# A change to a kernel

A Trainium2 kernel in raw Bass. Each change is traced through the code before it is run; then its result is given, and at the end why.

## The kernel

This version passes the check below.

~~~python
from contextlib import ExitStack
import numpy as np
import concourse.bass as bass
from concourse import mybir
P = 128
FIELDS = 40
D = 64
BATCH = 512
COUPLES = FIELDS // 2
TILES = COUPLES * COUPLES
DENSE = 16
SLOT_TILES = 2
SLOTS = TILES // SLOT_TILES
GROUP_TILES = 4
GROUPS = TILES // GROUP_TILES
GROUP_SLOTS = GROUP_TILES // SLOT_TILES
CHUNK_TILES = 8
CHUNKS = TILES // CHUNK_TILES
CHUNK_SLOTS = CHUNK_TILES // SLOT_TILES
CHUNK_COLS = CHUNK_TILES * P
Z_TILES = 64
Z_COUNT = -(-TILES // Z_TILES)
Z_GROUPS = Z_TILES // GROUP_TILES
QUAD = 32
DENSE_ROW = 3 * QUAD
H1, H2 = 512, 256
H1_TILES, H2_TILES = H1 // P, H2 // P
BATCH_TILES = BATCH // P
GATHER_RING = 4
PARTNER_RING = 4
RAW_RING = 3
SPLIT_RING = 4
U_RING = 2
PROD_RING = 4
T_RING = 2
Z_RING = 2
REDUCE_LAG = 4
LEAD_TILES = 6
LEAD_FROM = 7
GATHER_AHEAD = 2
VECTOR_CHUNKS = 12
F32 = mybir.dt.float32
F32R = mybir.dt.float32r
I32 = mybir.dt.int32
ALU = mybir.AluOpType
ACT = mybir.ActivationFunctionType
def couple_of(t):
    m = 0
    while (m + 1) * (m + 1) <= t:
        m += 1
    return m
def z_place(t):
    k, n = divmod(t, Z_TILES)
    groups = 4 if k < Z_COUNT - 1 else 3
    return k, n % groups, n // groups
def transposes_at(m):
    lead = LEAD_TILES if m >= LEAD_FROM else 0
    return max((m - 1) ** 2 if m else 0, m * m - lead)
def tower(nc, dense_t, ids, tables, w_pairs, w1, b1, w2, b2, w3, y):
    with ExitStack() as ctx:
        def sb(name, shape, dt=F32):
            return ctx.enter_context(nc.sbuf_tensor(name, shape, dt))
        def ps(name, shape):
            return ctx.enter_context(nc.psum_tensor(name, shape, F32))
        def sem(name):
            return ctx.enter_context(nc.semaphore(name))
        ids_sb = sb("ids_sb", [P, BATCH_TILES, FIELDS], I32)
        gathered = sb("gathered", [P, GATHER_RING, BATCH_TILES, 2 * D])
        partner = sb("partner", [P, PARTNER_RING, BATCH])
        mover = sb("mover", [P, FIELDS - 1, BATCH], F32R)
        w_raw = sb("w_raw", [P, RAW_RING, CHUNK_COLS])
        w_high = sb("w_high", [P, SPLIT_RING, CHUNK_COLS], F32R)
        w_low = sb("w_low", [P, SPLIT_RING, CHUNK_COLS], F32R)
        prod = sb("prod", [P, PROD_RING, SLOT_TILES, BATCH])
        z_sb = sb("z_sb", [P, Z_COUNT, BATCH])
        w1_sb = sb("w1_sb", [P, Z_COUNT, H1])
        w2_sb = sb("w2_sb", [P, H1_TILES, H2])
        w3_sb = sb("w3_sb", [P, H2_TILES])
        b1_sb = sb("b1_sb", [P, H1_TILES])
        b2_sb = sb("b2_sb", [P, H2_TILES])
        h1_sb = sb("h1_sb", [P, H1_TILES, BATCH])
        h2_sb = sb("h2_sb", [P, H2_TILES, BATCH])
        y_sb = sb("y_sb", [1, BATCH])
        identity = sb("identity", [P, P])
        selector = sb("selector", [P, 2 * QUAD - 2])
        u_ps = ps("u_ps", [P, U_RING * SLOT_TILES, BATCH])
        z_ps = ps("z_ps", [P, Z_RING, BATCH])
        t_ps = ps("t_ps", [P, T_RING, BATCH])
        last_z = (Z_COUNT - 1) % Z_RING
        h1_ps = [t_ps[:, 0, :], t_ps[:, 1, :], z_ps[:, 1 - last_z, :], u_ps[:, 0, :]]
        h2_ps = [u_ps[:, 1, :], u_ps[:, 2, :]]
        y_ps = u_ps[0:1, 3, :]
        ids_loaded = sem("ids_loaded")
        mlp_loaded = sem("mlp_loaded")
        dense_loaded = sem("dense_loaded")
        gather_landed = [sem(f"gather_landed{r}") for r in range(GATHER_RING)]
        w_loaded = [sem(f"w_loaded{r}") for r in range(RAW_RING)]
        identity_zeroed = sem("identity_zeroed")
        identity_ready = sem("identity_ready")
        selector_zeroed = sem("selector_zeroed")
        selector_ready = sem("selector_ready")
        dense_zeroed = sem("dense_zeroed")
        transposed = sem("transposed")
        partner_ready = sem("partner_ready")
        high_ready = sem("high_ready")
        low_ready = sem("low_ready")
        w_high_ready = sem("w_high_ready")
        w_low_vector = sem("w_low_vector")
        w_low_gpsimd = sem("w_low_gpsimd")
        u_ready = sem("u_ready")
        prod_ready = sem("prod_ready")
        sums_ready = sem("sums_ready")
        z_ready = sem("z_ready")
        h1_summed = sem("h1_summed")
        h1_ready = sem("h1_ready")
        h2_summed = sem("h2_summed")
        h2_ready = sem("h2_ready")
        y_summed = sem("y_summed")
        y_ready = sem("y_ready")
        y_stored = sem("y_stored")
        block = ctx.enter_context(nc.Block())
        def wait_low(eng, c):
            if c < VECTOR_CHUNKS:
                eng.wait_ge(w_low_vector, c + 1)
            else:
                eng.wait_ge(w_low_gpsimd, c - VECTOR_CHUNKS + 1)
        def slots_through_couple(m):
            return ((m + 1) ** 2 - 1) // SLOT_TILES + 1
        def chunk_at(c):
            return CHUNK_TILES * (c - SPLIT_RING + 1)
        split_steps = [(chunk_at(c), "split", c) for c in range(CHUNKS)]
        @block.sync
        def _(sp):
            sp.dma_start(ids_sb[:], ids.rearrange("(t p) f -> p t f", p=P)).then_inc(ids_loaded, 16)
            for c in range(CHUNKS):
                if c >= RAW_RING:
                    sp.wait_ge(w_high_ready, c - RAW_RING + 1)
                    wait_low(sp, c - RAW_RING)
                for half in range(2):
                    sp.dma_start(w_raw[half * D:(half + 1) * D, c % RAW_RING, :],
                                 w_pairs[c]).then_inc(w_loaded[c % RAW_RING], 16)
                if c == RAW_RING + 1:
                    sp.dma_start(w1_sb[:], w1.rearrange("k p n -> p k n")).then_inc(mlp_loaded, 16)
                    sp.dma_start(w2_sb[:], w2.rearrange("(k p) n -> p k n", p=P)).then_inc(mlp_loaded, 16)
                    sp.dma_start(w3_sb[:], w3).then_inc(mlp_loaded, 16)
                    sp.dma_start(b1_sb[:], b1).then_inc(mlp_loaded, 16)
                    sp.dma_start(b2_sb[:], b2).then_inc(mlp_loaded, 16)
                    sp.wait_ge(dense_zeroed, 1)
                    sp.dma_start(z_sb[DENSE_ROW:DENSE_ROW + DENSE, Z_COUNT - 1, :],
                                 dense_t).then_inc(dense_loaded, 16)
            sp.wait_ge(y_ready, 1)
            sp.dma_start(y.rearrange("b o -> o b"), y_sb[:]).then_inc(y_stored, 16)
            sp.wait_ge(y_stored, 16)
        @block.gpsimd
        def _(pool):
            def gather(m):
                if m >= GATHER_RING:
                    pool.wait_ge(transposed, m - GATHER_RING + 1)
                for f in range(2 * m, 2 * m + 2):
                    for bt in range(BATCH_TILES):
                        nc.gpsimd.indirect_dma_start(
                            out=gathered[:, m % GATHER_RING, bt, (f % 2) * D:(f % 2 + 1) * D],
                            out_offset=None,
                            in_=tables[f],
                            in_offset=bass.IndirectOffsetOnAxis(ap=ids_sb[:, bt, f:f + 1], axis=0),
                        ).then_inc(gather_landed[m % GATHER_RING], 16)
            def make_low(c):
                pool.wait_ge(w_high_ready, c + 1)
                nc.gpsimd.tensor_tensor(w_low[:, c % SPLIT_RING, :], w_raw[:, c % RAW_RING, :],
                                        w_high[:, c % SPLIT_RING, :].bitcast(F32),
                                        ALU.subtract).then_inc(w_low_gpsimd, 1)
            nc.gpsimd.memset(identity[:], 0.0).then_inc(identity_zeroed, 1)
            pool.wait_ge(identity_zeroed, 1)
            nc.gpsimd.affine_select(out=identity[:], in_=identity[:], compare_op=ALU.not_equal, fill=1.0,
                                    base=0, pattern=[[-1, P]], channel_multiplier=1).then_inc(identity_ready, 1)
            pool.wait_ge(ids_loaded, 16)
            steps = [(transposes_at(max(m - GATHER_AHEAD, 0)) - 1, "gather", m) for m in range(COUPLES)]
            steps += [s for s in split_steps if s[2] >= VECTOR_CHUNKS]
            for _, what, n in sorted(steps, key=lambda s: s[0]):
                if what == "gather":
                    gather(n)
                else:
                    make_low(n)
        @block.scalar
        def _(act):
            def make_high(c):
                act.wait_ge(w_loaded[c % RAW_RING], 32 * (c // RAW_RING + 1))
                if c >= SPLIT_RING:
                    act.wait_ge(u_ready, CHUNK_SLOTS * (c - SPLIT_RING + 1))
                nc.scalar.copy(w_high[:, c % SPLIT_RING, :], w_raw[:, c % RAW_RING, :]).then_inc(w_high_ready, 1)
            def take_couple(m):
                act.wait_ge(transposed, m + 1)
                if m >= PARTNER_RING:
                    act.wait_ge(prod_ready, slots_through_couple(m - PARTNER_RING))
                    act.wait_ge(low_ready, m - PARTNER_RING + 1)
                t = t_ps[:, m % T_RING, :]
                nc.scalar.copy(partner[:, m % PARTNER_RING, :], t).then_inc(partner_ready, 1)
                nc.scalar.copy(mover[0:D, 2 * m, :], t[0:D, :]).then_inc(high_ready, 1)
                if 2 * m + 1 < FIELDS - 1:
                    nc.scalar.copy(mover[D:P, 2 * m + 1, :], t[D:P, :]).then_inc(high_ready, 1)
            def take_z(k):
                act.wait_ge(sums_ready, min(Z_GROUPS * (k + 1), GROUPS))
                rows = P if k < Z_COUNT - 1 else DENSE_ROW
                nc.scalar.copy(z_sb[0:rows, k, :], z_ps[0:rows, k % Z_RING, :]).then_inc(z_ready, 1)
            steps = list(split_steps)
            steps += [(transposes_at(m) + 0.5, "couple", m) for m in range(COUPLES)]
            steps += [(Z_TILES * (k + 1) + SLOT_TILES * REDUCE_LAG, "z", k) for k in range(Z_COUNT - 1)]
            for _, what, n in sorted(steps, key=lambda s: s[0]):
                if what == "split":
                    make_high(n)
                elif what == "couple":
                    take_couple(n)
                else:
                    take_z(n)
            take_z(Z_COUNT - 1)
            act.wait_ge(mlp_loaded, 5 * 16)
            for n in range(H1_TILES):
                act.wait_ge(h1_summed, n + 1)
                nc.scalar.activation(h1_sb[:, n, :], h1_ps[n], ACT.Relu, bias=b1_sb[:, n:n + 1]).then_inc(h1_ready, 1)
            for n in range(H2_TILES):
                act.wait_ge(h2_summed, n + 1)
                nc.scalar.activation(h2_sb[:, n, :], h2_ps[n], ACT.Relu, bias=b2_sb[:, n:n + 1]).then_inc(h2_ready, 1)
            act.wait_ge(y_summed, 1)
            nc.scalar.copy(y_sb[:], y_ps).then_inc(y_ready, 1)
        @block.vector
        def _(dve):
            def multiply(s):
                first, last = (couple_of(t) for t in (SLOT_TILES * s, SLOT_TILES * s + 1))
                dve.wait_ge(partner_ready, last + 1)
                dve.wait_ge(u_ready, s + 1)
                if s >= PROD_RING:
                    dve.wait_ge(sums_ready, (s - PROD_RING) // GROUP_SLOTS + 1)
                r = first % PARTNER_RING
                if first == last:
                    by = partner[:, r, :].unsqueeze(1).to_broadcast([P, SLOT_TILES, BATCH])
                else:
                    by = partner[:, r:r + 2, :]
                u = SLOT_TILES * (s % U_RING)
                nc.vector.tensor_tensor(prod[:, s % PROD_RING, :, :], u_ps[:, u:u + SLOT_TILES, :], by,
                                        ALU.mult).then_inc(prod_ready, 1)
            def make_mover_low(m):
                dve.wait_ge(high_ready, min(2 * (m + 1), FIELDS - 1))
                raw = partner[:, m % PARTNER_RING, :]
                low = nc.vector.tensor_tensor(mover[D:P, 2 * m, :], raw[0:D, :],
                                              mover[0:D, 2 * m, :].bitcast(F32), ALU.subtract)
                if 2 * m + 1 < FIELDS - 1:
                    low = nc.vector.tensor_tensor(mover[0:D, 2 * m + 1, :], raw[D:P, :],
                                                  mover[D:P, 2 * m + 1, :].bitcast(F32), ALU.subtract)
                low.then_inc(low_ready, 1)
            def make_low(c):
                dve.wait_ge(w_high_ready, c + 1)
                nc.vector.tensor_tensor(w_low[:, c % SPLIT_RING, :], w_raw[:, c % RAW_RING, :],
                                        w_high[:, c % SPLIT_RING, :].bitcast(F32),
                                        ALU.subtract).then_inc(w_low_vector, 1)
            nc.vector.memset(selector[:], 0.0).then_inc(selector_zeroed, 1)
            dve.wait_ge(selector_zeroed, 1)
            for q in range(2):
                nc.vector.memset(selector[q * D:(q + 1) * D, QUAD - 2 + q:QUAD - 1 + q], 1.0).then_inc(selector_ready, 1)
            nc.vector.memset(z_sb[DENSE_ROW:P, Z_COUNT - 1, :], 0.0).then_inc(dense_zeroed, 1)
            steps = [s for s in split_steps if s[2] < VECTOR_CHUNKS]
            steps += [(transposes_at(m) + 0.6, "low", m) for m in range(COUPLES)]
            steps += [(SLOT_TILES * (s + 1), "multiply", s) for s in range(SLOTS)]
            for _, what, n in sorted(steps, key=lambda s: s[0]):
                if what == "split":
                    make_low(n)
                elif what == "low":
                    make_mover_low(n)
                else:
                    multiply(n)
        @block.tensor
        def _(pe):
            def transpose_couple(m):
                pe.wait_ge(gather_landed[m % GATHER_RING], 2 * BATCH_TILES * 16 * (m // GATHER_RING + 1))
                if m >= T_RING:
                    pe.wait_ge(high_ready, 2 * (m - T_RING + 1))
                for bt in range(BATCH_TILES):
                    last = nc.tensor.transpose(t_ps[:, m % T_RING, bt * P:(bt + 1) * P],
                                               gathered[:, m % GATHER_RING, bt, :], identity[:])
                last.then_inc(transposed, 1)
            def multiply(t):
                m = couple_of(t)
                i = t - m * m
                c, n = divmod(t, CHUNK_TILES)
                s, k = divmod(t, SLOT_TILES)
                if n == 0:
                    pe.wait_ge(w_high_ready, c + 1)
                    wait_low(pe, c)
                if i == 2 * m:
                    pe.wait_ge(low_ready, m + 1)
                if k == 0 and s >= U_RING:
                    pe.wait_ge(prod_ready, s - U_RING + 1)
                out = u_ps[:, SLOT_TILES * (s % U_RING) + k, :]
                cols = slice(n * P, (n + 1) * P)
                nc.tensor.matmul(out, w_high[:, c % SPLIT_RING, cols], mover[:, i, :], start=True, stop=False)
                last = nc.tensor.matmul(out, w_low[:, c % SPLIT_RING, cols], mover[:, i, :], start=False, stop=True)
                if k == SLOT_TILES - 1:
                    last.then_inc(u_ready, 1)
            def sum_group(g):
                pe.wait_ge(prod_ready, GROUP_SLOTS * (g + 1))
                for t in range(GROUP_TILES * g, GROUP_TILES * (g + 1)):
                    k, q, r = z_place(t)
                    if t % Z_TILES == 0 and k >= Z_RING:
                        pe.wait_ge(z_ready, k - Z_RING + 1)
                    final = r == z_rows[k, q] - 1
                    at = QUAD - 2 - 2 * r
                    last = nc.tensor.matmul(z_ps[QUAD * q:QUAD * (q + 1), k % Z_RING, :],
                                            selector[:, at:at + QUAD],
                                            prod[:, t // SLOT_TILES % PROD_RING, t % SLOT_TILES, :],
                                            start=(r == 0), stop=final)
                last.then_inc(sums_ready, 1)
            def layer1(k, n):
                return nc.tensor.matmul(h1_ps[n], w1_sb[:, k, n * P:(n + 1) * P], z_sb[:, k, :],
                                        start=(k == 0), stop=(k == Z_COUNT - 1))
            z_rows = {}
            for t in range(TILES):
                k, q, r = z_place(t)
                z_rows[k, q] = r + 1
            transpose_before = {}
            for m in range(COUPLES):
                transpose_before.setdefault(transposes_at(m), []).append(m)
            pe.wait_ge(identity_ready, 1)
            for t in range(TILES):
                for m in transpose_before.get(t, []):
                    transpose_couple(m)
                multiply(t)
                done = (t + 1) // SLOT_TILES - REDUCE_LAG
                if (t + 1) % GROUP_TILES == 0 and done >= 0:
                    if done == 0:
                        pe.wait_ge(selector_ready, 2)
                    sum_group(done // GROUP_SLOTS)
            pe.wait_ge(mlp_loaded, 5 * 16)
            pe.wait_ge(high_ready, FIELDS - 1)
            pe.wait_ge(z_ready, Z_COUNT - 1)
            for n in range(2):
                for k in range(Z_COUNT - 1):
                    layer1(k, n)
            sum_group(GROUPS - 1)
            for n in range(2, H1_TILES):
                for k in range(Z_COUNT - 1):
                    layer1(k, n)
            pe.wait_ge(dense_loaded, 16)
            pe.wait_ge(z_ready, Z_COUNT)
            for n in range(H1_TILES):
                layer1(Z_COUNT - 1, n).then_inc(h1_summed, 1)
            for k in range(H1_TILES):
                pe.wait_ge(h1_ready, k + 1)
                for n in range(H2_TILES):
                    last = nc.tensor.matmul(h2_ps[n], w2_sb[:, k, n * P:(n + 1) * P], h1_sb[:, k, :],
                                            start=(k == 0), stop=(k == H1_TILES - 1))
                    if k == H1_TILES - 1:
                        last.then_inc(h2_summed, 1)
            for k in range(H2_TILES):
                pe.wait_ge(h2_ready, k + 1)
                last = nc.tensor.matmul(y_ps, w3_sb[:, k:k + 1], h2_sb[:, k, :],
                                        start=(k == 0), stop=(k == H2_TILES - 1))
            last.then_inc(y_summed, 1)
def pair_index(i, j):
    return i * FIELDS - i * (i + 1) // 2 + j - i - 1
def kernel(**inputs):
    import concourse.bacc as bacc
    from concourse.bass_utils import run_bass_kernel_spmd
    w = np.asarray(inputs["L0_rec_W"])
    w_tiles = np.zeros((TILES, 2, D, D), w.dtype)
    w1 = np.asarray(inputs["W_top1"])
    w1_rows = np.zeros((Z_COUNT, P, H1), w1.dtype)
    for t in range(TILES):
        m = couple_of(t)
        i = t - m * m
        k, q, r = z_place(t)
        for side in range(2):
            j = 2 * m + side
            if i < j:
                w_tiles[t, side] = w[pair_index(i, j)]
                w1_rows[k, QUAD * q + 2 * r + side] = w1[pair_index(i, j)]
    w1_rows[Z_COUNT - 1, DENSE_ROW:DENSE_ROW + DENSE] = w1[-DENSE:]
    w_pairs = w_tiles.reshape(CHUNKS, CHUNK_TILES, 2, D, D).transpose(0, 3, 1, 2, 4).reshape(CHUNKS, D, CHUNK_COLS)
    arrays = {
        "dense_t": np.asarray(inputs["dense_ctx"]).T,
        "ids": np.asarray(inputs["ids"]),
        "w_pairs": w_pairs,
        "w1": w1_rows,
        "b1": np.asarray(inputs["b_top1"]).reshape(H1_TILES, P).T,
        "w2": np.asarray(inputs["W_top2"]),
        "b2": np.asarray(inputs["b_top2"]).reshape(H2_TILES, P).T,
        "w3": np.asarray(inputs["W_top3"]).reshape(H2_TILES, P).T,
    }
    for f in range(FIELDS):
        arrays[f"tbl_{f}"] = np.asarray(inputs[f"tbl_{f}"])
    arrays = {f"in_{name}": np.ascontiguousarray(a) for name, a in arrays.items()}
    nc = bacc.Bacc("TRN2", target_bir_lowering=False, num_devices=1)
    ap = {
        name[3:]: nc.dram_tensor(name, a.shape, mybir.dt.from_np(a.dtype), kind="ExternalInput").ap()
        for name, a in arrays.items()
    }
    y = nc.dram_tensor("out_y", (BATCH, 1), F32, kind="ExternalOutput").ap()
    tower(nc, ap["dense_t"], ap["ids"], [ap[f"tbl_{f}"] for f in range(FIELDS)], ap["w_pairs"],
          ap["w1"], ap["b1"], ap["w2"], ap["b2"], ap["w3"], y)
    result = run_bass_kernel_spmd(nc, [arrays], core_ids=[0])
    return result.results[0]["out_y"]
~~~

## The check

Each version is built for the chip and then run in the instruction-level simulator with its race detector on. The run must end, and the outputs must be finite and agree with the reference within bounds. A version can fail by a data race, a semaphore race, a deadlock, NaN or inf, wrong values, a read of memory that it has not written, or a refusal by the build. The simulator fills memory that was never written with NaN and refuses most reads of bytes that still belong to an earlier tile.

## Change 1, to the kernel above

~~~diff
--- before.py
+++ after.py
@@ -30,15 +30,24 @@
 PARTNER_RING = 4
 RAW_RING = 3
 SPLIT_RING = 4
-U_RING = 2
-PROD_RING = 4
-T_RING = 2
-Z_RING = 2
-REDUCE_LAG = 4
+U_RING = 3
+PROD_RING = 6
+Z_RING = 1
+HOT_RING = 2
+HOT_COUPLES = (0, 2, 3)
+HOT_ROWS = 1000
+HOT_TILES = 8
+HOT_P = HOT_ROWS // HOT_TILES
+HOT_LEAD = 4
+SUM_LAG = 6
 LEAD_TILES = 6
 LEAD_FROM = 7
 GATHER_AHEAD = 2
-VECTOR_CHUNKS = 12
+SPLIT_LEAD = 16
+LOW_LATE = 3
+LOW_PARTS = 2
+GPSIMD_FROM = 12
+GPSIMD_EVERY = 1
 F32 = mybir.dt.float32
 F32R = mybir.dt.float32r
 I32 = mybir.dt.int32
@@ -53,10 +62,27 @@
     k, n = divmod(t, Z_TILES)
     groups = 4 if k < Z_COUNT - 1 else 3
     return k, n % groups, n // groups
+def hot_number(q):
+    return 2 * HOT_COUPLES.index(q // 2) + q % 2
+def gather_number(m):
+    return sum(x not in HOT_COUPLES for x in range(m))
+def by_gpsimd(c):
+    return c >= GPSIMD_FROM and (c - GPSIMD_FROM) % GPSIMD_EVERY == 0
+def low_count(c):
+    return sum(by_gpsimd(x) == by_gpsimd(c) for x in range(c + 1))
 def transposes_at(m):
     lead = LEAD_TILES if m >= LEAD_FROM else 0
     return max((m - 1) ** 2 if m else 0, m * m - lead)
-def tower(nc, dense_t, ids, tables, w_pairs, w1, b1, w2, b2, w3, y):
+def bank_steps():
+    steps = []
+    for m in range(COUPLES):
+        at = transposes_at(m)
+        if m in HOT_COUPLES:
+            steps += [(at - 2, "hot", 2 * m), (at - 1, "hot", 2 * m + 1), (at - 0.5, "pair", m)]
+        else:
+            steps.append((at, "couple", m))
+    return sorted(steps)
+def tower(nc, dense_t, ids, ids_t, tables, w_pairs, w1, b1, w2, b2, w3, y):
     with ExitStack() as ctx:
         def sb(name, shape, dt=F32):
             return ctx.enter_context(nc.sbuf_tensor(name, shape, dt))
@@ -78,18 +104,31 @@
         w3_sb = sb("w3_sb", [P, H2_TILES])
         b1_sb = sb("b1_sb", [P, H1_TILES])
         b2_sb = sb("b2_sb", [P, H2_TILES])
-        h1_sb = sb("h1_sb", [P, H1_TILES, BATCH])
-        h2_sb = sb("h2_sb", [P, H2_TILES, BATCH])
+        hidden = w_raw[:].rearrange("p r c -> p (r c)").rearrange("p (n b) -> p n b", b=BATCH)
+        h1_sb = hidden[:, 0:H1_TILES, :]
+        h2_sb = hidden[:, H1_TILES:H1_TILES + H2_TILES, :]
         y_sb = sb("y_sb", [1, BATCH])
+        halves_sum = sb("halves_sum", [P, 3 * D], F32R)
+        hot_row = sb("hot_row", [P, HOT_TILES])
+        hot_row_int = sb("hot_row_int", [P, HOT_TILES], I32)
+        hot_table = z_sb[:, 0:HOT_RING, :]
+        hot_ids = z_sb[:, HOT_RING:2 * HOT_RING, :].bitcast(I32)
+        top = FIELDS - 1
+        one_hot = [mover[:, top - HOT_TILES * (r + 1):top - HOT_TILES * r, :] for r in range(HOT_RING)]
+        top -= HOT_TILES * HOT_RING
+        hot_split = [mover[:, top - 2 * (r + 1):top - 2 * r, :].rearrange("p a (k c) -> p (a k) c", c=2 * D)
+                     for r in range(HOT_RING)]
         identity = sb("identity", [P, P])
         selector = sb("selector", [P, 2 * QUAD - 2])
         u_ps = ps("u_ps", [P, U_RING * SLOT_TILES, BATCH])
         z_ps = ps("z_ps", [P, Z_RING, BATCH])
-        t_ps = ps("t_ps", [P, T_RING, BATCH])
-        last_z = (Z_COUNT - 1) % Z_RING
-        h1_ps = [t_ps[:, 0, :], t_ps[:, 1, :], z_ps[:, 1 - last_z, :], u_ps[:, 0, :]]
-        h2_ps = [u_ps[:, 1, :], u_ps[:, 2, :]]
-        y_ps = u_ps[0:1, 3, :]
+        t_ps = ps("t_ps", [P, BATCH])
+        tail = [(s, u_ps[:, SLOT_TILES * (s % U_RING) + k, :]) for s in range(SLOTS - U_RING, SLOTS)
+                for k in range(SLOT_TILES)]
+        h1_ps = [t_ps[:, :]] + [bank for _, bank in tail[:3]]
+        left_at = [0] + [s + 1 for s, _ in tail[:3]]
+        h2_ps = [tail[3][1], tail[4][1]]
+        y_ps = tail[5][1][0:1, :]
         ids_loaded = sem("ids_loaded")
         mlp_loaded = sem("mlp_loaded")
         dense_loaded = sem("dense_loaded")
@@ -100,9 +139,16 @@
         selector_zeroed = sem("selector_zeroed")
         selector_ready = sem("selector_ready")
         dense_zeroed = sem("dense_zeroed")
-        transposed = sem("transposed")
+        bank_filled = sem("bank_filled")
+        bank_left = sem("bank_left")
+        hot_loaded = [sem(f"hot_loaded{r}") for r in range(HOT_RING)]
+        hot_rows_numbered = sem("hot_rows_numbered")
+        hot_rows_ready = sem("hot_rows_ready")
+        hot_high_ready = sem("hot_high_ready")
+        hot_ready = sem("hot_ready")
+        halves_zeroed = sem("halves_zeroed")
+        halves_ready = sem("halves_ready")
         partner_ready = sem("partner_ready")
-        high_ready = sem("high_ready")
         low_ready = sem("low_ready")
         w_high_ready = sem("w_high_ready")
         w_low_vector = sem("w_low_vector")
@@ -120,18 +166,50 @@
         y_stored = sem("y_stored")
         block = ctx.enter_context(nc.Block())
         def wait_low(eng, c):
-            if c < VECTOR_CHUNKS:
-                eng.wait_ge(w_low_vector, c + 1)
+            eng.wait_ge(w_low_gpsimd if by_gpsimd(c) else w_low_vector, LOW_PARTS * low_count(c))
+        gathered_couples = [m for m in range(COUPLES) if m not in HOT_COUPLES]
+        banked = bank_steps()
+        bank_number = {(kind, n): k for k, (_, kind, n) in enumerate(banked)}
+        def wait_bank_left(eng, k):
+            _, kind, n = banked[k]
+            if kind == "pair":
+                eng.wait_ge(partner_ready, n + 1)
             else:
-                eng.wait_ge(w_low_gpsimd, c - VECTOR_CHUNKS + 1)
+                eng.wait_ge(bank_left, sum(x[1] != "pair" for x in banked[:k + 1]))
+        def hot_ring_left(eng, n):
+            if n >= HOT_RING:
+                q = 2 * HOT_COUPLES[(n - HOT_RING) // 2] + n % 2
+                eng.wait_ge(bank_filled, bank_number["hot", q] + 1)
         def slots_through_couple(m):
             return ((m + 1) ** 2 - 1) // SLOT_TILES + 1
         def chunk_at(c):
-            return CHUNK_TILES * (c - SPLIT_RING + 1)
+            return CHUNK_TILES * c - SPLIT_LEAD
         split_steps = [(chunk_at(c), "split", c) for c in range(CHUNKS)]
+        hot_steps = []
+        for m in HOT_COUPLES:
+            for q in (2 * m, 2 * m + 1):
+                at = banked[bank_number["hot", q]][0] - HOT_LEAD
+                if hot_number(q) >= HOT_RING:
+                    last = hot_number(q) - HOT_RING
+                    at = max(at, banked[bank_number["hot", 2 * HOT_COUPLES[last // 2] + last % 2]][0] + 0.1)
+                hot_steps.append((at, "hot table", q))
+        low_steps = [(chunk_at(c) + LOW_LATE * (part + 1), "split", (c, part))
+                     for c in range(CHUNKS) for part in range(LOW_PARTS)]
         @block.sync
         def _(sp):
+            def load_hot(q):
+                n = hot_number(q)
+                if n >= HOT_RING:
+                    sp.wait_ge(hot_ready, n - HOT_RING + 1)
+                r = n % HOT_RING
+                rows = tables[q].rearrange("(p k) d -> p (k d)", k=HOT_TILES)
+                for a, b in ((0, 112), (112, HOT_P)):
+                    sp.dma_start(hot_table[a:b, r, :], rows[a:b, :]).then_inc(hot_loaded[r], 16)
+                sp.dma_start(hot_ids[:, r, :], ids_t[q:q + 1, :].to_broadcast([P, BATCH])).then_inc(hot_loaded[r], 16)
             sp.dma_start(ids_sb[:], ids.rearrange("(t p) f -> p t f", p=P)).then_inc(ids_loaded, 16)
+            hot_fields = [q for _, _, q in hot_steps]
+            for q in hot_fields[:HOT_RING]:
+                load_hot(q)
             for c in range(CHUNKS):
                 if c >= RAW_RING:
                     sp.wait_ge(w_high_ready, c - RAW_RING + 1)
@@ -139,7 +217,10 @@
                 for half in range(2):
                     sp.dma_start(w_raw[half * D:(half + 1) * D, c % RAW_RING, :],
                                  w_pairs[c]).then_inc(w_loaded[c % RAW_RING], 16)
-                if c == RAW_RING + 1:
+                if c == RAW_RING - 1:
+                    for q in hot_fields[HOT_RING:]:
+                        load_hot(q)
+                if c == RAW_RING + len(hot_fields):
                     sp.dma_start(w1_sb[:], w1.rearrange("k p n -> p k n")).then_inc(mlp_loaded, 16)
                     sp.dma_start(w2_sb[:], w2.rearrange("(k p) n -> p k n", p=P)).then_inc(mlp_loaded, 16)
                     sp.dma_start(w3_sb[:], w3).then_inc(mlp_loaded, 16)
@@ -154,33 +235,38 @@
         @block.gpsimd
         def _(pool):
             def gather(m):
-                if m >= GATHER_RING:
-                    pool.wait_ge(transposed, m - GATHER_RING + 1)
+                r = gather_number(m) % GATHER_RING
+                if gather_number(m) >= GATHER_RING:
+                    last = gathered_couples[gather_number(m) - GATHER_RING]
+                    pool.wait_ge(bank_filled, bank_number["couple", last] + 1)
                 for f in range(2 * m, 2 * m + 2):
                     for bt in range(BATCH_TILES):
                         nc.gpsimd.indirect_dma_start(
-                            out=gathered[:, m % GATHER_RING, bt, (f % 2) * D:(f % 2 + 1) * D],
+                            out=gathered[:, r, bt, (f % 2) * D:(f % 2 + 1) * D],
                             out_offset=None,
                             in_=tables[f],
                             in_offset=bass.IndirectOffsetOnAxis(ap=ids_sb[:, bt, f:f + 1], axis=0),
-                        ).then_inc(gather_landed[m % GATHER_RING], 16)
-            def make_low(c):
+                        ).then_inc(gather_landed[r], 16)
+            def make_low(c, part):
                 pool.wait_ge(w_high_ready, c + 1)
-                nc.gpsimd.tensor_tensor(w_low[:, c % SPLIT_RING, :], w_raw[:, c % RAW_RING, :],
-                                        w_high[:, c % SPLIT_RING, :].bitcast(F32),
+                cols = slice(part * CHUNK_COLS // LOW_PARTS, (part + 1) * CHUNK_COLS // LOW_PARTS)
+                nc.gpsimd.tensor_tensor(w_low[:, c % SPLIT_RING, cols], w_raw[:, c % RAW_RING, cols],
+                                        w_high[:, c % SPLIT_RING, cols].bitcast(F32),
                                         ALU.subtract).then_inc(w_low_gpsimd, 1)
             nc.gpsimd.memset(identity[:], 0.0).then_inc(identity_zeroed, 1)
             pool.wait_ge(identity_zeroed, 1)
             nc.gpsimd.affine_select(out=identity[:], in_=identity[:], compare_op=ALU.not_equal, fill=1.0,
                                     base=0, pattern=[[-1, P]], channel_multiplier=1).then_inc(identity_ready, 1)
+            nc.gpsimd.iota(hot_row_int[:], pattern=[[1, HOT_TILES]], base=0,
+                           channel_multiplier=HOT_TILES).then_inc(hot_rows_numbered, 1)
             pool.wait_ge(ids_loaded, 16)
-            steps = [(transposes_at(max(m - GATHER_AHEAD, 0)) - 1, "gather", m) for m in range(COUPLES)]
-            steps += [s for s in split_steps if s[2] >= VECTOR_CHUNKS]
+            steps = [(transposes_at(max(m - GATHER_AHEAD, 0)) - 1, "gather", m) for m in gathered_couples]
+            steps += [s for s in low_steps if by_gpsimd(s[2][0])]
             for _, what, n in sorted(steps, key=lambda s: s[0]):
                 if what == "gather":
                     gather(n)
                 else:
-                    make_low(n)
+                    make_low(*n)
         @block.scalar
         def _(act):
             def make_high(c):
@@ -188,26 +274,47 @@
                 if c >= SPLIT_RING:
                     act.wait_ge(u_ready, CHUNK_SLOTS * (c - SPLIT_RING + 1))
                 nc.scalar.copy(w_high[:, c % SPLIT_RING, :], w_raw[:, c % RAW_RING, :]).then_inc(w_high_ready, 1)
+            def make_hot_high(q):
+                r = hot_number(q) % HOT_RING
+                act.wait_ge(hot_loaded[r], 3 * 16 * (hot_number(q) // HOT_RING + 1))
+                hot_ring_left(act, hot_number(q))
+                nc.scalar.copy(hot_split[r][0:HOT_P, :, 0:D],
+                               hot_table[0:HOT_P, r, :].rearrange("p (k d) -> p k d", d=D)).then_inc(hot_high_ready, 1)
+            def take_hot(q):
+                act.wait_ge(bank_filled, bank_number["hot", q] + 1)
+                nc.scalar.copy(mover[:, q, :], t_ps[:, :]).then_inc(bank_left, 1)
+            def take_partner(m):
+                if m >= PARTNER_RING:
+                    last = m - PARTNER_RING
+                    act.wait_ge(prod_ready, slots_through_couple(last))
+                    if last not in HOT_COUPLES:
+                        act.wait_ge(low_ready, gather_number(last) + 1)
+                return nc.scalar.copy(partner[:, m % PARTNER_RING, :], t_ps[:, :]).then_inc(partner_ready, 1)
+            def take_pair(m):
+                act.wait_ge(bank_filled, bank_number["pair", m] + 1)
+                take_partner(m)
             def take_couple(m):
-                act.wait_ge(transposed, m + 1)
-                if m >= PARTNER_RING:
-                    act.wait_ge(prod_ready, slots_through_couple(m - PARTNER_RING))
-                    act.wait_ge(low_ready, m - PARTNER_RING + 1)
-                t = t_ps[:, m % T_RING, :]
-                nc.scalar.copy(partner[:, m % PARTNER_RING, :], t).then_inc(partner_ready, 1)
-                nc.scalar.copy(mover[0:D, 2 * m, :], t[0:D, :]).then_inc(high_ready, 1)
+                act.wait_ge(bank_filled, bank_number["couple", m] + 1)
+                take_partner(m)
+                copy = nc.scalar.copy(mover[0:D, 2 * m, :], t_ps[0:D, :])
                 if 2 * m + 1 < FIELDS - 1:
-                    nc.scalar.copy(mover[D:P, 2 * m + 1, :], t[D:P, :]).then_inc(high_ready, 1)
+                    copy = nc.scalar.copy(mover[D:P, 2 * m + 1, :], t_ps[D:P, :])
+                copy.then_inc(bank_left, 1)
             def take_z(k):
                 act.wait_ge(sums_ready, min(Z_GROUPS * (k + 1), GROUPS))
                 rows = P if k < Z_COUNT - 1 else DENSE_ROW
                 nc.scalar.copy(z_sb[0:rows, k, :], z_ps[0:rows, k % Z_RING, :]).then_inc(z_ready, 1)
-            steps = list(split_steps)
-            steps += [(transposes_at(m) + 0.5, "couple", m) for m in range(COUPLES)]
-            steps += [(Z_TILES * (k + 1) + SLOT_TILES * REDUCE_LAG, "z", k) for k in range(Z_COUNT - 1)]
+            steps = split_steps + banked + hot_steps
+            steps += [(Z_TILES * (k + 1) + SLOT_TILES * (SUM_LAG - GROUP_SLOTS), "z", k) for k in range(Z_COUNT - 1)]
             for _, what, n in sorted(steps, key=lambda s: s[0]):
                 if what == "split":
                     make_high(n)
+                elif what == "hot table":
+                    make_hot_high(n)
+                elif what == "hot":
+                    take_hot(n)
+                elif what == "pair":
+                    take_pair(n)
                 elif what == "couple":
                     take_couple(n)
                 else:
@@ -239,7 +346,7 @@
                 nc.vector.tensor_tensor(prod[:, s % PROD_RING, :, :], u_ps[:, u:u + SLOT_TILES, :], by,
                                         ALU.mult).then_inc(prod_ready, 1)
             def make_mover_low(m):
-                dve.wait_ge(high_ready, min(2 * (m + 1), FIELDS - 1))
+                wait_bank_left(dve, bank_number["couple", m])
                 raw = partner[:, m % PARTNER_RING, :]
                 low = nc.vector.tensor_tensor(mover[D:P, 2 * m, :], raw[0:D, :],
                                               mover[0:D, 2 * m, :].bitcast(F32), ALU.subtract)
@@ -247,36 +354,76 @@
                     low = nc.vector.tensor_tensor(mover[0:D, 2 * m + 1, :], raw[D:P, :],
                                                   mover[D:P, 2 * m + 1, :].bitcast(F32), ALU.subtract)
                 low.then_inc(low_ready, 1)
-            def make_low(c):
+            def make_low(c, part):
                 dve.wait_ge(w_high_ready, c + 1)
-                nc.vector.tensor_tensor(w_low[:, c % SPLIT_RING, :], w_raw[:, c % RAW_RING, :],
-                                        w_high[:, c % SPLIT_RING, :].bitcast(F32),
+                cols = slice(part * CHUNK_COLS // LOW_PARTS, (part + 1) * CHUNK_COLS // LOW_PARTS)
+                nc.vector.tensor_tensor(w_low[:, c % SPLIT_RING, cols], w_raw[:, c % RAW_RING, cols],
+                                        w_high[:, c % SPLIT_RING, cols].bitcast(F32),
                                         ALU.subtract).then_inc(w_low_vector, 1)
+            def make_hot(q):
+                r = hot_number(q) % HOT_RING
+                hot_ring_left(dve, hot_number(q))
+                dve.wait_ge(hot_loaded[r], 3 * 16 * (hot_number(q) // HOT_RING + 1))
+                for k in range(HOT_TILES):
+                    nc.vector.tensor_scalar(one_hot[r][0:HOT_P, k, :], hot_ids[0:HOT_P, r, :],
+                                            hot_row[0:HOT_P, k:k + 1], None, ALU.is_equal)
+                dve.wait_ge(hot_high_ready, hot_number(q) + 1)
+                nc.vector.tensor_tensor(hot_split[r][0:HOT_P, :, D:2 * D],
+                                        hot_table[0:HOT_P, r, :].rearrange("p (k d) -> p k d", d=D),
+                                        hot_split[r][0:HOT_P, :, 0:D].bitcast(F32),
+                                        ALU.subtract).then_inc(hot_ready, 1)
+            dve.wait_ge(hot_rows_numbered, 1)
+            nc.vector.tensor_copy(hot_row[:], hot_row_int[:]).then_inc(hot_rows_ready, 1)
+            dve.wait_ge(identity_ready, 1)
+            nc.vector.memset(halves_sum[:].bitcast(F32), 0.0).then_inc(halves_zeroed, 1)
+            dve.wait_ge(halves_zeroed, 1)
+            for q in range(2):
+                half = slice(q * D, (q + 1) * D)
+                nc.vector.tensor_copy(halves_sum[half, D:2 * D], identity[half, half]).then_inc(halves_ready, 1)
+            dve.wait_ge(hot_rows_ready, 1)
             nc.vector.memset(selector[:], 0.0).then_inc(selector_zeroed, 1)
             dve.wait_ge(selector_zeroed, 1)
             for q in range(2):
                 nc.vector.memset(selector[q * D:(q + 1) * D, QUAD - 2 + q:QUAD - 1 + q], 1.0).then_inc(selector_ready, 1)
             nc.vector.memset(z_sb[DENSE_ROW:P, Z_COUNT - 1, :], 0.0).then_inc(dense_zeroed, 1)
-            steps = [s for s in split_steps if s[2] < VECTOR_CHUNKS]
-            steps += [(transposes_at(m) + 0.6, "low", m) for m in range(COUPLES)]
+            steps = [s for s in low_steps if not by_gpsimd(s[2][0])]
+            steps += hot_steps
+            steps += [(transposes_at(m) + 0.6, "low", m) for m in gathered_couples]
             steps += [(SLOT_TILES * (s + 1), "multiply", s) for s in range(SLOTS)]
             for _, what, n in sorted(steps, key=lambda s: s[0]):
                 if what == "split":
-                    make_low(n)
+                    make_low(*n)
+                elif what == "hot table":
+                    make_hot(n)
                 elif what == "low":
                     make_mover_low(n)
                 else:
                     multiply(n)
         @block.tensor
         def _(pe):
-            def transpose_couple(m):
-                pe.wait_ge(gather_landed[m % GATHER_RING], 2 * BATCH_TILES * 16 * (m // GATHER_RING + 1))
-                if m >= T_RING:
-                    pe.wait_ge(high_ready, 2 * (m - T_RING + 1))
-                for bt in range(BATCH_TILES):
-                    last = nc.tensor.transpose(t_ps[:, m % T_RING, bt * P:(bt + 1) * P],
-                                               gathered[:, m % GATHER_RING, bt, :], identity[:])
-                last.then_inc(transposed, 1)
+            def fill_bank(k):
+                _, kind, n = banked[k]
+                if kind == "couple":
+                    count = gather_number(n)
+                    r = count % GATHER_RING
+                    pe.wait_ge(gather_landed[r], 2 * BATCH_TILES * 16 * (count // GATHER_RING + 1))
+                elif kind == "hot":
+                    pe.wait_ge(hot_ready, hot_number(n) + 1)
+                if k:
+                    wait_bank_left(pe, k - 1)
+                if kind == "couple":
+                    for bt in range(BATCH_TILES):
+                        last = nc.tensor.transpose(t_ps[:, bt * P:(bt + 1) * P], gathered[:, r, bt, :], identity[:])
+                elif kind == "hot":
+                    r = hot_number(n) % HOT_RING
+                    for j in range(HOT_TILES):
+                        last = nc.tensor.matmul(t_ps[:, :], hot_split[r][0:HOT_P, j, :], one_hot[r][0:HOT_P, j, :],
+                                                start=(j == 0), stop=(j == HOT_TILES - 1))
+                else:
+                    for q in range(2):
+                        last = nc.tensor.matmul(t_ps[:, :], halves_sum[:, D - q * D:D - q * D + P],
+                                                mover[:, 2 * n + q, :], start=(q == 0), stop=(q == 1))
+                last.then_inc(bank_filled, 1)
             def multiply(t):
                 m = couple_of(t)
                 i = t - m * m
@@ -285,8 +432,8 @@
                 if n == 0:
                     pe.wait_ge(w_high_ready, c + 1)
                     wait_low(pe, c)
-                if i == 2 * m:
-                    pe.wait_ge(low_ready, m + 1)
+                if i == 2 * m and m not in HOT_COUPLES:
+                    pe.wait_ge(low_ready, gather_number(m) + 1)
                 if k == 0 and s >= U_RING:
                     pe.wait_ge(prod_ready, s - U_RING + 1)
                 out = u_ps[:, SLOT_TILES * (s % U_RING) + k, :]
@@ -315,29 +462,31 @@
             for t in range(TILES):
                 k, q, r = z_place(t)
                 z_rows[k, q] = r + 1
-            transpose_before = {}
-            for m in range(COUPLES):
-                transpose_before.setdefault(transposes_at(m), []).append(m)
             pe.wait_ge(identity_ready, 1)
+            pe.wait_ge(selector_ready, 2)
+            pe.wait_ge(halves_ready, 2)
+            next_group = 0
+            next_step = 0
             for t in range(TILES):
-                for m in transpose_before.get(t, []):
-                    transpose_couple(m)
+                while next_step < len(banked) and banked[next_step][0] <= t:
+                    fill_bank(next_step)
+                    next_step += 1
                 multiply(t)
-                done = (t + 1) // SLOT_TILES - REDUCE_LAG
-                if (t + 1) % GROUP_TILES == 0 and done >= 0:
-                    if done == 0:
-                        pe.wait_ge(selector_ready, 2)
-                    sum_group(done // GROUP_SLOTS)
+                while ((t + 1) % GROUP_TILES == 0 and (t + 1) // SLOT_TILES >= GROUP_SLOTS * next_group + SUM_LAG
+                       + GROUP_SLOTS * (next_group % Z_GROUPS == 0)):
+                    sum_group(next_group)
+                    next_group += 1
             pe.wait_ge(mlp_loaded, 5 * 16)
-            pe.wait_ge(high_ready, FIELDS - 1)
+            wait_bank_left(pe, len(banked) - 1)
             pe.wait_ge(z_ready, Z_COUNT - 1)
-            for n in range(2):
+            for n in range(H1_TILES):
+                if left_at[n]:
+                    pe.wait_ge(prod_ready, left_at[n])
                 for k in range(Z_COUNT - 1):
                     layer1(k, n)
-            sum_group(GROUPS - 1)
-            for n in range(2, H1_TILES):
-                for k in range(Z_COUNT - 1):
-                    layer1(k, n)
+                while next_group < GROUPS and GROUP_SLOTS * (next_group + 1) <= left_at[n] + 1:
+                    sum_group(next_group)
+                    next_group += 1
             pe.wait_ge(dense_loaded, 16)
             pe.wait_ge(z_ready, Z_COUNT)
             for n in range(H1_TILES):
@@ -359,6 +508,9 @@
 def kernel(**inputs):
     import concourse.bacc as bacc
     from concourse.bass_utils import run_bass_kernel_spmd
+    small = [f for f in range(FIELDS) if inputs[f"tbl_{f}"].shape[0] == HOT_ROWS][:2 * len(HOT_COUPLES)]
+    others = [f for f in range(FIELDS) if f not in small]
+    order = [(small if q // 2 in HOT_COUPLES else others).pop(0) for q in range(FIELDS)]
     w = np.asarray(inputs["L0_rec_W"])
     w_tiles = np.zeros((TILES, 2, D, D), w.dtype)
     w1 = np.asarray(inputs["W_top1"])
@@ -370,13 +522,16 @@
         for side in range(2):
             j = 2 * m + side
             if i < j:
-                w_tiles[t, side] = w[pair_index(i, j)]
-                w1_rows[k, QUAD * q + 2 * r + side] = w1[pair_index(i, j)]
+                a, b = order[i], order[j]
+                p = pair_index(min(a, b), max(a, b))
+                w_tiles[t, side] = w[p] if a < b else w[p].T
+                w1_rows[k, QUAD * q + 2 * r + side] = w1[p]
     w1_rows[Z_COUNT - 1, DENSE_ROW:DENSE_ROW + DENSE] = w1[-DENSE:]
     w_pairs = w_tiles.reshape(CHUNKS, CHUNK_TILES, 2, D, D).transpose(0, 3, 1, 2, 4).reshape(CHUNKS, D, CHUNK_COLS)
     arrays = {
         "dense_t": np.asarray(inputs["dense_ctx"]).T,
-        "ids": np.asarray(inputs["ids"]),
+        "ids": np.asarray(inputs["ids"])[:, order],
+        "ids_t": np.asarray(inputs["ids"])[:, order].T,
         "w_pairs": w_pairs,
         "w1": w1_rows,
         "b1": np.asarray(inputs["b_top1"]).reshape(H1_TILES, P).T,
@@ -393,7 +548,7 @@
         for name, a in arrays.items()
     }
     y = nc.dram_tensor("out_y", (BATCH, 1), F32, kind="ExternalOutput").ap()
-    tower(nc, ap["dense_t"], ap["ids"], [ap[f"tbl_{f}"] for f in range(FIELDS)], ap["w_pairs"],
+    tower(nc, ap["dense_t"], ap["ids"], ap["ids_t"], [ap[f"tbl_{f}"] for f in order], ap["w_pairs"],
           ap["w1"], ap["b1"], ap["w2"], ap["b2"], ap["w3"], y)
     result = run_bass_kernel_spmd(nc, [arrays], core_ids=[0])
     return result.results[0]["out_y"]
~~~

### Trace

1. The diff in order.
   - Constants: U_RING 3, PROD_RING 6, Z_RING 1, T_RING removed; hot-field constants; SPLIT_LEAD 16; low parts of two; chunks 12 and up on GpSimd.
   - Helpers: `hot_number`, `gather_number`, `low_count`, `bank_steps`.
   - Buffers: h1/h2 alias `w_raw`; `hot_table`/`hot_ids` alias `z_sb` rows 0..3; `one_hot`/`hot_split` alias the top of `mover`; new `halves_sum`, `hot_row`, `hot_row_int`; `t_ps` is one bank; tail banks are remapped.
   - Semaphores: `bank_filled`/`bank_left` replace `transposed`/`high_ready`; hot and halves semaphores are new.
   - SP: hot loads, MLP load later. GpSimd: iota, gathers for cold couples, half-chunk lows. ACT: hot high, hot, pair and couple copies. DVE: one-hot and set-up. PE: `fill_bank`, new sum schedule and tail.
   - Host: field permutation.

2. Space. PSUM: 6 + 1 + 1 = 8 banks, exactly full. SBUF bytes per partition: 640+8192+8192+79872+12288+16384+16384+24576+14336+14336+4096+32+2048+768+64+512+248 = 202968, against about 212800. It fits by about 10 KB.

3. Aliases in `mover`. `top` is 39, so `one_hot` is rows 31..38 and 23..30, and `hot_split` is rows 21..22 and 19..20. The first ordinary writer is couple 9 (rows 18, 19), filled at t=75. The last hot fill is q=7, at step 8. ACT reaches couple 9 only after `bank_filled` passes every hot fill, and the PE itself waited on `hot_ready`. Closed.

4. Aliases in `z_sb`. `take_z(0)` waits `sums_ready` 16, reached after t=71. By then the PE has waited `hot_ready` 6, which follows each DVE read of the table and ids, each ACT read (through `hot_high_ready`) and each load. The dense rows are in index 6, outside the alias. Reuse within the ring: `load_hot(4)` waits `hot_ready` 1, so both readers of slot 0 are done; it also orders the later increments of `hot_loaded[0]` after both waits for 48.

5. h1/h2 over `w_raw`: 3×1024 = 6×512 columns. Could GpSimd still read raw chunk 49? The PE executes `wait_low(pe, 49)` before its matmuls, and ACT writes h1 only after `h1_summed`. Closed.

6. Bank steps: hot0 −2, hot1 −1, pair0 −0.5, couple1 1, hot4 2, hot5 3, pair2 3.5, hot6 7, hot7 8, pair3 8.5, couple4 16. Each fill waits until the previous occupant has left: `partner_ready` n+1 for a pair, the non-pair count of `bank_left` otherwise. Couple 1 has count 3 and hot4 count 4, matching ACT's order. `take_couple` increments after its last copy; on a strict FIFO engine that stands for the partner copy too.

7. Diagonal products of hot couples skip `low_ready`. Is mover 2m then written? `fill_bank` for the pair waits for `bank_left` of hot 2m+1, hence of 2m also, and precedes t = m². For m=2, pair2 at 3.5 runs before t=4. Closed.

8. Cyclic waits at the start. ACT order: split0, split1, hot table 0 and 1, take hot0, table 4, take hot1, table 5, pair0, split2, couple1, hot4, hot5, table 6, pair2, table 7. DVE order: lows of chunks 0 and 1 mixed with hot0 and hot1, then hot4, hot5, low of couple 1, multiply 0, chunk 2 part 0, hot6, hot7, multiply 1. Hot7 stands before multiply 1 and needs table 7, which needs pair2, filled at t=4. Does the PE reach t=4? Slots 0 and 1 need no `prod_ready`, and t=3 needs `low_ready` 1, already issued at 1.6. It does. SP loads hot4..7 after chunk 2; hot7 needs `hot_ready` 4, available before, so chunk 3 follows. No cycle.

9. Steady rings. Group 0 and group 1 are summed at t=15 (8 ≥ 6+2, and 8 ≥ 8). DVE slot 6 needs `sums_ready` 1; PE slot 7 needs `prod_ready` 5, so both advance. At a Z boundary: group 15 runs at t=71, group 16 at t=79 after `z_ready` 1. DVE slot 37 needs 16 sums, slot 38 needs 17; PE slot 39 needs only 37 products. ACT has `take_z(0)` at 72, before couple 9 at 75. With one Z bank the overwrite waits for the copy. Closed.

10. Splits: c at 8c−16 waits `u_ready` 4(c−3), meaning tiles through 8c−25, already behind. The c=4 split at 16 waits tile 7. `low_count` times 2 gives 2(c+1) on DVE, and 2(c−11) on GpSimd from chunk 12; each semaphore has one producer engine.

11. Gathers: numbers skip couples 0, 2, 3. Couple 7 has number 4, reusing couple 1's slot after its `bank_filled`; the PE expects 128·(n//4+1) on that slot, from eight DMAs of 16. Consistent.

12. Tail: slots 197, 198, 199 use banks 4/5, 0/1, 2/3. h1 is t, 4, 5, 0 with waits 0, 198, 198, 199. After the loop `next_group` is 98; group 98 runs at n=1 (198 ≤ 199), group 99 at n=3 (200 ≤ 200) and waits 200 products, which frees banks 1, 2, 3 for h2 and y. All 100 groups are summed, so `take_z(6)` runs.

13. Values. `hot_row[p,k]` = 8p+k matches `"(p k) d"` with p=125; ids below 1000 compare exactly in fp32. The matmul puts high in rows 0..63, low in 64..127. `halves_sum` columns 64:192 put high+low in the first half, columns 0:128 in the second, and they accumulate to the partner. Weights under permutation: `w[p].T` when a > b, and w1 follows p. Correct.

14. Legality. The iota is on GpSimd in SBUF, and DVE `is_equal` takes a [P,1] fp32 pointer. `halves_sum` is cleared through `bitcast(F32)` then fed as F32R; the Trainium skill does not say how a builder treats an F32R operand written that way. The bytes are zero, and all other F32R data is written as F32R. This stays the one doubt, with no printed line against it.

15. Forecast: no fault follows from the lines. The riskiest access is reuse of the single `t_ps` bank across hot, pair and couple fills, closed by `wait_bank_left(pe, k - 1)`. Residual risk lies in the F32R clear and the assumption of six 1000-row tables. A pass is expected.

Verdict before the run: it passes the check (chance of passing: 77 in 100).

### Result

The version passed the check.

## Why change 1 passed

A near version deadlocked:

~~~text
DeadlockException: Deadlock detected!
simulate(): machine quiescent with 14 timeline(s) still parked — deadlock:
  Core 0: DVE waits for SP, SP waits for DVE.
  Core 0: DVE is stuck at I-1259 (TensorScalarPtr, kernel.py:367): hot_loaded1 (Sem118) is 96 and must be >= 144. SP I-90 (DMACopy, kernel.py:207) would add 16, but comes 2 instructions after I-87, where SP is stuck; 2 more instructions would add to it.
  Core 0: SP is stuck at I-87 (DMACopy, kernel.py:218): w_low_vector (Sem128) is 5 and must be >= 6. DVE I-1273 (TensorTensor, kernel.py:359) would add 1, but
~~~

From that version to this one:

~~~diff
--- before.py
+++ after.py
@@ -218,6 +218,7 @@
                     sp.dma_start(w_raw[half * D:(half + 1) * D, c % RAW_RING, :],
                                  w_pairs[c]).then_inc(w_loaded[c % RAW_RING], 16)
-                if RAW_RING - 1 <= c < RAW_RING - 1 + len(hot_fields) - HOT_RING:
-                    load_hot(hot_fields[c - (RAW_RING - 1) + HOT_RING])
+                if c == RAW_RING - 1:
+                    for q in hot_fields[HOT_RING:]:
+                        load_hot(q)
                 if c == RAW_RING + len(hot_fields):
                     sp.dma_start(w1_sb[:], w1.rearrange("k p n -> p k n")).then_inc(mlp_loaded, 16)
~~~

The place most easily broken is SP's load order against DVE's step order. DVE's sorted steps run chunk 2 part 0 (at 3), hot 6 (3), hot 7 (4), and only then chunk 2 part 1 (6). So hot 7's table must arrive without needing that last half.

This version issues every remaining table under `if c == RAW_RING - 1:`, that is at c=2, before `if c >= RAW_RING:` first makes SP wait. The loads wait for `hot_ready` 1 to 4. The fourth comes from DVE's hot 5 at -0.9, which has, of the chunk halves, only those of chunks 0 and 1 ahead of it, so SP gets through.

The near version loaded one table per chunk, at c=2, 3, 4 and 5, so hot 7's load followed chunk 5's. Chunk 5 reuses chunk 2's raw slot and waits for `w_low_vector` 2·3 = 6. The message shows 5 there, with DVE parked at `hot_loaded1`, which holds 96 and needs 3·48 = 144. Each engine waits for something behind the other's blocked instruction.

The deciding rule comes from the code and the message: each engine issues in program order, so a load queued behind a wait cannot feed the engine that wait depends on when only a later step of that same engine, behind the one that needs the load, can meet the wait.

The trace in hindsight. The forecast was right. Step 8 decided it: it lists DVE's order through "chunk 2 part 0, hot6, hot7" and closes the SP side with "SP loads hot4..7 after chunk 2; hot7 needs `hot_ready` 4, available before". It did not mention that chunk 2's second half stands behind hot 7, the half on which the near version parked. Step 14's doubt about the F32R clear and step 15's assumption of six 1000-row tables are settled for this build and simulator run. The run settles neither for a chip, which is not run. The table sizes rest on input lines that are not printed.

To carry over. When loads for one consumer are interleaved into a queue that also waits on ring slots, write out the consumer's step order and check that no load sits behind a ring wait which only a later step of that same consumer can meet.
